# A change to a kernel

A Trainium2 kernel in raw Bass. Each change is traced through the code before it is run; then its result is given, and at the end why.

## The inputs

The reference program's inputs, by name, type and shape:

~~~text
L0_attn_a_x: float32 [8, 512, 128]
L0_attn_a_W_in: float32 [128, 128]
L0_attn_a_Kx: float32 [64, 1, 3]
L0_attn_a_Kz: float32 [64, 1, 3]
L0_attn_a_W_xproj: float32 [24, 64]
L0_attn_a_W_dt: float32 [64, 8]
L0_attn_a_b_dt: float32 [64]
L0_attn_a_A_log: float32 [64, 8]
L0_attn_a_D: float32 [64]
L0_attn_a_W_out: float32 [128, 128]
L0_attn_b_Wq: float32 [128, 128]
L0_attn_b_bq: float32 [128]
L0_attn_b_Wk: float32 [128, 128]
L0_attn_b_bk: float32 [128]
L0_attn_b_Wv: float32 [128, 128]
L0_attn_b_bv: float32 [128]
L0_attn_b_Wo: float32 [128, 128]
L0_attn_b_bo: float32 [128]
L0_ffn_w_router: float32 [128, 8]
L0_ffn_w_gating: float32 [128, 8]
L0_ffn_w_gate: float32 [8, 128, 512]
L0_ffn_w_up: float32 [8, 128, 512]
L0_ffn_w_down: float32 [8, 512, 128]
~~~

## The kernel

This version passes the check below. Parts that the changes do not touch are left out, as marked.

~~~python
import contextlib
import numpy as np
import concourse.bass as bass
from concourse import mybir
from concourse.alu_op_type import AluOpType as ALU
F32 = mybir.dt.float32
F32R = mybir.dt.float32r
ACT = mybir.ActivationFunctionType
AX = mybir.AxisListType.X
B, L, D = 8, 512, 128
P = 128
TT = L // P
INNER, DSTATE, DTRANK = 64, 8, 8
KT = INNER * DSTATE // P
HEADS, HD = 16, 8
CHUNK, LEFT = 10, 25
QT = 100
NQT = -(-L // QT)
KW = QT + LEFT + 1
E, F = 8, 512
NCH = E * F // P
CPE = F // P
LAG = 4
HH_SSM, HH_ATT = (0, 1, 2, 3), (0, 1, 2, 3)
EDGE_PACE = 1.5
FORM_SSM, FORM_ATT = "tanh", "tanh"
EPS = 1e-5
NEG = -1e30
_COLS = {}
DBG = {}
def _layout():
    at = 0
    for name, n in (("w_bc", 16), ("w_dtx", 128), ("w_dt", 128), ("w_q", 128), ("w_k", 128), ("w_v", 128),
                    ("w_in", 128), ("k_conv", 3),
                    ("b_dt", 1), ("a_log", KT), ("d_skip", 1), ("w_out_y", 128), ("w_out_z", 128),
                    ("w_route", 2 * E), ("b_q", 4), ("b_k", 4),
                    ("b_v", 128), ("w_o", 128), ("b_o", 128), ("ident", 128),
                    ("mask", KW), ("sel", E), ("lo_ssm", 1), ("lo_q", 1),
                    ("lo_k", 1)):
        _COLS[name] = (at, n)
        at += n
    return at
NPACK = _layout()
NRAW = _COLS["w_in"][0]
def build(nc, x_d, pack_d, wg_d, wu_d, wd_d, out_d):
    ctx = contextlib.ExitStack()
    with ctx:
        def sb(name, shape, dt=F32):
            return ctx.enter_context(nc.sbuf_tensor(name, shape, dt))
        def sem(name):
            s = ctx.enter_context(nc.semaphore(name))
            sems.append(s)
            return s
        sems = []
        pack = sb("pack", [P, NPACK - NRAW])
        def pk(name):
            at, n = _COLS[name]
            return pack[:, at - NRAW:at - NRAW + n] if at >= NRAW else raw[:, at:at + n]
# ... lines 59 to 70 left out
        x1 = sb("x1", [P, TT, D])
        x2 = sb("x2", [P, TT, D])
# ... lines 73 to 95 left out
        xb2, zb, delta, tot, cv, sxT = (arena[:, i, :] for i in range(6))
        btile, ctile = arena[:, 6, :], arena[:, 7:9, :]
        dec = arena[:, 4:6, :]
# ... lines 99 to 101 left out
        NU = 8 * KW
# ... lines 103 to 113 left out
        XW = L + 2
# ... lines 115 to 120 left out
        pg = [ctx.enter_context(nc.psum_tensor(f"pg{i}", [P, L], F32)) for i in range(3)]
        pu = [ctx.enter_context(nc.psum_tensor(f"pu{i}", [P, L], F32)) for i in range(2)]
        pd = ctx.enter_context(nc.psum_tensor("pd", [P, L], F32))
        side_ps = [ctx.enter_context(nc.psum_tensor(f"ps{i}", [P, L], F32)) for i in range(2)]
        packed, raw_loaded, res_loaded, stored = sem("packed"), sem("raw_loaded"), sem("res_loaded"), sem("stored")
# ... lines 126 to 139 left out
        bx_done, dec_exp, scan_done = sem("bx_done"), sem("dec_exp"), sem("scan_done")
        y_part, y_done = sem("y_part"), sem("y_done")
        x_hi, q_lo_m, ones_set = sem("x_hi"), sem("q_lo_m"), sem("ones_set")
        s_max, s_sub, s_exp, x2_bias = sem("s_max"), sem("s_sub"), sem("s_exp"), sem("x2_bias")
        act_step, dve_step, pool_step = sem("act_step"), sem("dve_step"), sem("pool_step")
        class Chain:
            def __init__(self, eng, s):
                self.eng, self.s, self.n = eng, s, 0
            def count(self, ins):
                self.n += 1
                ins.then_inc(self.s, 1)
            def wait(self):
                self.eng.wait_ge(self.s, self.n)
            def __call__(self, ins):
                self.count(ins)
                self.wait()
        class Banks:
            def __init__(self):
                self.n = {}
                self.sf = {}; self.sr = {}
            def take(self, pe, name):
                u = self.n[name] = len(self.n)
                self.sf[u] = DBG.get("pe")
                if u >= 2:
                    pe.wait_ge(bank_free[u % 2], u // 2)
                return side_ps[u % 2]
            def ps(self, name):
                return side_ps[self.n[name] % 2]
            def fill(self, ins, name):
                ins.then_inc(bank_full[self.n[name] % 2], 1)
            def wait(self, eng, name):
                u = self.n[name]
                eng.wait_ge(bank_full[u % 2], u // 2 + 1)
            def free(self, ins, name):
                self.sr[self.n[name]] = DBG.get("cur")
                ins.then_inc(bank_free[self.n[name] % 2], 1)
            def wait_free(self, eng, name):
                u = self.n[name]
                eng.wait_ge(bank_free[u % 2], u // 2 + 1)
        def split3(out, w, x_parts, first=True, last=True):
            nc.tensor.matmul(out, w[0], x_parts[0], start=first, stop=False)
            nc.tensor.matmul(out, w[0], x_parts[1], start=False, stop=False)
            return nc.tensor.matmul(out, w[1], x_parts[0], start=False, stop=last)
        def pairs(rows_d):
            return rows_d.rearrange("(i r) l d -> i r l d", r=2)
        def rows(x):
            return x[:, :, :].rearrange("p t d -> p (t d)")
# ... lines 187 to 190 left out
        def norm_dve(dve, link, kind, k, x, xn):
            stats, rstd_done, out = ln_sems[kind]
            for t in range(TT):
                link.count(nc.vector.bn_stats(bn6[:, t, :], x[:, t, :]))
            link.wait()
            for t in range(TT):
                nc.vector.bn_aggr(mv[:, t, :], bn6[:, t, :]).then_inc(stats, 1)
            yield 1
            dve.wait_ge(rstd_done, k + 1)
            for t in range(TT):
                nc.vector.tensor_scalar(xn[:, t, :], x[:, t, :], mv[:, t, 0:1], rstd[:, t:t + 1],
                                        ALU.subtract, ALU.mult).then_inc(out, 1)
        def norm_pool(pool, link, kind, k):
            stats, rstd_done, _ = ln_sems[kind]
            pool.wait_ge(stats, TT * (k + 1))
            link(nc.gpsimd.tensor_scalar(rstd[:, :], mv[:, :, 1], EPS, None, ALU.add))
            nc.gpsimd.tensor_tensor(rstd[:, :], rstd[:, :], half[:, :], ALU.pow).then_inc(rstd_done, 1)
        def norm_pe(pe, b, kind, k, name, xn):
            ps = b.take(pe, name)
            pe.wait_ge(ln_sems[kind][2], TT * (k + 1))
            for t in range(TT):
                last = nc.tensor.transpose(ps[:, t * P:(t + 1) * P], xn[:, t, :], ident)
            b.fill(last, name)
        class Finish:
            @staticmethod
            def programs():
                return dict(pe=Finish.pe, dve=Finish.dve)
            @staticmethod
            def pe(pe, link, b, ph, k):
                yield ph.o
                name = (ph, "fin")
                ps = b.take(pe, name)
                if not ph.first:
                    pe.wait_ge(ffn_ready, ph.m)
                for t in range(TT):
                    last = nc.tensor.transpose(ps[:, t * P:(t + 1) * P], ffn_out[:, t * P:(t + 1) * P], ident)
                b.fill(last, name)
            @staticmethod
            def dve(dve, link, b, ph, k):
                yield ph.o
                name, (src, dst) = (ph, "fin"), ph.fin
                b.wait(dve, name)
                b.free(nc.vector.tensor_tensor(rows(dst), b.ps(name)[:, :], rows(src), ALU.add), name)
                b.wait_free(dve, name)
        class Head:
            @staticmethod
            def programs():
                return dict(pe=Head.pe, act=Head.act, dve=Head.dve, pool=Head.pool)
            @staticmethod
            def at(ph):
                return ph.t_head
            @staticmethod
            def pe(pe, link, b, ph, k):
                t0, slot = ph.t_head, ph.slot
                yield t0 + 2
                norm_pe(pe, b, "ffn_ln", k, (ph, "ln2"), xn_arena)
                yield t0 + 4
                name = (ph, "route")
                ps = b.take(pe, name)
                pe.wait_ge(fx_f32, k + 1)
                for t in range(TT):
                    last = nc.tensor.matmul(ps[:, t * 2 * E:(t + 1) * 2 * E], fx[slot][:, t * P:(t + 1) * P],
                                            pk("w_route"), start=True, stop=True)
                b.fill(last, name)
                yield t0 + 7, 1
                name = (ph, "mixT")
                ps = b.take(pe, name)
                pe.wait_ge(mix_ready, k + 1)
                for t in range(TT):
                    last = nc.tensor.transpose(ps[0:2 * E, t * P:(t + 1) * P], cwhl[:, t, :], ident)
                b.fill(last, name)
            @staticmethod
            def act(act, link, b, ph, k):
                t0, slot = ph.t_head, ph.slot
                yield t0 + 3
                b.wait(act, (ph, "ln2"))
                ps = b.ps((ph, "ln2"))
                nc.scalar.copy(fx[slot][:, :], ps[:, :]).then_inc(fx_f32, 1)
                nc.scalar.copy(fxh[slot][:, :], ps[:, :]).then_inc(fx_hi, 1)
                yield t0 + 5
                b.wait_free(act, (ph, "route"))
                nc.scalar.activation(lg[:, :, 0, :], lg[:, :, 0, :], ACT.Exp).then_inc(route_exp, 1)
                nc.scalar.activation(lg[:, :, 1, :], lg[:, :, 1, :], ACT.Exp, scale=10.0).then_inc(route_exp, 1)
                yield t0 + 7, 1
                b.wait(act, (ph, "mixT"))
                b.free(nc.scalar.copy(cwT[slot], b.ps((ph, "mixT"))[0:2 * E, :]), (ph, "mixT"))
            @staticmethod
            def dve(dve, link, b, ph, k):
                t0, slot = ph.t_head, ph.slot
                yield t0
                for s in norm_dve(dve, link, "ffn_ln", k, ph.x_out, xn_arena):
                    yield t0 + s
                yield t0 + 4
                dve.wait_ge(fx_hi, k + 1)
                b.free(nc.vector.tensor_tensor(fxl[slot][:, :], b.ps((ph, "ln2"))[:, :],
                                               fxh[slot][:, :].bitcast(F32), ALU.subtract), (ph, "ln2"))
                yield t0 + 5
                name = (ph, "route")
                b.wait(dve, name)
                lps = b.ps(name)[:, 0:TT * 2 * E].rearrange("p (t k e) -> p t k e", t=TT, k=2)
                link(nc.vector.reduce_max(lmax[:, :, :], lps, AX))
                b.free(nc.vector.tensor_tensor(lg[:, :, :, :], lps,
                                               lmax[:, :, :].unsqueeze(3).broadcast_to([P, TT, 2, E]), ALU.subtract), name)
                yield t0 + 6
                dve.wait_ge(route_exp, 2 * (k + 1))
                link(nc.vector.reduce_sum(cws[:, :, :], lg[:, :, :, :], AX))
                link(nc.vector.reciprocal(cws[:, :, :], cws[:, :, :]))
                link(nc.vector.tensor_tensor(lg[:, :, :, :], lg[:, :, :, :],
                                             cws[:, :, :].unsqueeze(3).broadcast_to([P, TT, 2, E]), ALU.mult))
                link(nc.vector.tensor_tensor(cw[:, :, :], lg[:, :, 0, :], lg[:, :, 1, :], ALU.mult))
                link(nc.vector.reduce_sum(cws[:, :, 0], cw[:, :, :], AX))
                link(nc.vector.tensor_scalar(cws[:, :, 0], cws[:, :, 0], 1e-9, None, ALU.add))
                link(nc.vector.reciprocal(cws[:, :, 1], cws[:, :, 0]))
                link(nc.vector.tensor_tensor(cw[:, :, :], cw[:, :, :],
                                             cws[:, :, 1].unsqueeze(2).broadcast_to([P, TT, E]), ALU.mult))
                link(nc.vector.tensor_copy(cwh[:, :, :], cw[:, :, :]))
                link.count(nc.vector.tensor_copy(cwhl[:, :, 0:E], cwh[:, :, :].bitcast(F32)))
                nc.vector.tensor_tensor(cwhl[:, :, E:2 * E], cw[:, :, :], cwh[:, :, :].bitcast(F32),
                                        ALU.subtract).then_inc(mix_ready, 1)
            @staticmethod
            def pool(pool, link, b, ph, k):
                yield ph.t_head
                norm_pool(pool, link, "ffn_ln", k)
        class Ssm:
            @staticmethod
            def programs():
                return dict(pe=Ssm.pe, act=Ssm.act, dve=Ssm.dve, pool=Ssm.pool)
            @staticmethod
            def pe(pe, link, b, ph, k0):
                yield 2
                norm_pe(pe, b, "ssm_ln", k0, (ph, "ln1"), xn_arena)
                yield 4
                ps = b.take(pe, (ph, "win"))
                b.wait_free(pe, (ph, "ln1"))
                b.fill(nc.tensor.matmul(ps[:, :], pk("w_in"), sxT, start=True, stop=True), (ph, "win"))
                yield 8.5
                pe.wait_ge(xs_done, k0 + 1)
                ps = b.take(pe, (ph, "dt"))
                for v in range(2):
                    last = nc.tensor.matmul(ps[:, :], wdt[v][:, :], xs, start=v == 0, stop=v == 1)
                b.fill(last, (ph, "dt"))
                for k in range(KT):
                    for w, name in ((0, (ph, "b", k)), (DSTATE, (ph, "c", k))):
                        yield 9 + 3 * k + (1.5 if w else 0)
                        ps = b.take(pe, name)
                        for v in range(2):
                            last = nc.tensor.matmul(ps[:, :],
                                                    wbc[v][:, w + 2 * k:w + 2 * k + 2, :].rearrange("p a b -> p (a b)"),
                                                    xs, start=v == 0, stop=v == 1)
                        b.fill(last, name)
                yield 25
                ps = b.take(pe, (ph, "proj"))
                pe.wait_ge(y_done, KT * (k0 + 1))
                for t in range(TT):
                    out = ps[:, t * P:(t + 1) * P]
                    nc.tensor.matmul(out, tot[:, t * P:(t + 1) * P], pk("w_out_y"), start=True, stop=False)
                    last = nc.tensor.matmul(out, zb[0:INNER, t * P:(t + 1) * P], pk("w_out_z")[0:INNER, :],
                                            start=False, stop=True)
                b.fill(last, (ph, "proj"))
            @staticmethod
            def act(act, link, b, ph, k0):
                yield 3
                b.wait(act, (ph, "ln1"))
                b.free(nc.scalar.copy(sxT, b.ps((ph, "ln1"))[:, :]), (ph, "ln1"))
                yield 6
                b.wait_free(act, (ph, "win"))
                nc.scalar.activation(xb2[0:INNER, :], cv[0:INNER, :], ACT.Silu).then_inc(silu_x, 1)
                nc.scalar.activation(xb2[INNER:P, :], cv[0:INNER, :], ACT.Silu).then_inc(silu_x, 1)
                nc.scalar.activation(zb[0:INNER, :], cv[INNER:P, :], ACT.Silu).then_inc(silu_x, 1)
                act.wait_ge(silu_x, 3 * k0 + 2)
                nc.scalar.activation(xsm, xb2, ACT.Copy, scale=pk("lo_ssm")).then_inc(xs_m, 1)
                yield 9
                b.wait_free(act, (ph, "dt"))
                link(nc.scalar.activation(delta, delta, ACT.Exp))
                yield 10
                nc.scalar.activation(delta, delta, ACT.Ln, bias=1.0).then_inc(dt_soft, 1)
                for k in range(KT):
                    yield 10 + 3 * k
                    if k >= 1:
                        act.wait_ge(scan_done, KT * k0 + k)
                    b.wait(act, (ph, "b", k))
                    b.free(nc.scalar.activation(btile, b.ps((ph, "b", k))[:, :], ACT.Tanh), (ph, "b", k))
                    yield 11 + 3 * k
                    if k >= 2:
                        act.wait_ge(y_done, KT * k0 + k - 1)
                    b.wait(act, (ph, "c", k))
                    b.free(nc.scalar.activation(ctile[:, k % 2, :], b.ps((ph, "c", k))[:, :], ACT.Tanh, scale=-1.0),
                           (ph, "c", k))
                    if k == 0:
                        yield 11.5
                        act.wait_ge(delta_done, k0 + 1)
                    if k in (0, 2):
                        yield 11 + 3 * k
                        for kk in (k, k + 1):
                            if kk >= 2:
                                act.wait_ge(y_part, KT * k0 + kk - 1)
                            nc.scalar.activation(dec[:, kk % 2, :], delta, ACT.Exp,
                                                 scale=neg_a[:, kk:kk + 1]).then_inc(dec_exp, 1)
            @staticmethod
            def dve(dve, link, b, ph, k0):
                yield 0.5
                dve.wait_ge(raw_loaded, 16 * (k0 + 1))
                for s in norm_dve(dve, link, "ssm_ln", k0, x_raw, xn_arena):
                    yield s
                yield 5
                b.wait(dve, (ph, "win"))
                ps, kc = b.ps((ph, "win")), pk("k_conv")
                link(nc.vector.tensor_scalar(cv, ps[:, :], kc[:, 1:2], None, ALU.mult))
                link(nc.vector.scalar_tensor_tensor(cv[:, 1:L], ps[:, 0:L - 1], kc[:, 0:1], cv[:, 1:L], ALU.mult, ALU.add))
                b.free(nc.vector.scalar_tensor_tensor(cv[:, 0:L - 1], ps[:, 1:L], kc[:, 2:3], cv[:, 0:L - 1],
                                                      ALU.mult, ALU.add), (ph, "win"))
                yield 7
                dve.wait_ge(xs_m, k0 + 1)
                nc.vector.tensor_tensor(xs, xb2, xsm.bitcast(F32), ALU.subtract).then_inc(xs_done, 1)
                yield 8.5
                b.wait(dve, (ph, "dt"))
                b.free(nc.vector.tensor_scalar(delta, b.ps((ph, "dt"))[:, :], pk("b_dt"), 20.0, ALU.add, ALU.min),
                       (ph, "dt"))
                yield 11
                dve.wait_ge(dt_soft, k0 + 1)
                nc.vector.tensor_scalar(delta, delta, 1e-4, 1.0, ALU.max, ALU.min).then_inc(delta_done, 1)
                for k in range(KT + 1):
                    yield 12 + 3 * k
                    if k >= 1:
                        dve.wait_ge(y_part, KT * k0 + k)
                        y = ctile[:, (k - 1) % 2, :]
                        if k == 1:
                            ins = nc.vector.scalar_tensor_tensor(tot, xb2, pk("d_skip"), y, ALU.mult, ALU.add)
                        else:
                            dve.wait_ge(y_done, KT * k0 + k - 1)
                            ins = nc.vector.tensor_tensor(tot, tot, y, ALU.add)
                        ins.then_inc(y_done, 1)
                    if k < KT:
                        d = dec[:, k % 2, :]
                        dve.wait_ge(dec_exp, KT * k0 + k + 1)
                        link(nc.vector.tensor_scalar(d, d, 1e-4, 1.0, ALU.max, ALU.min))
                        dve.wait_ge(bx_done, KT * k0 + k + 1)
                        link(nc.vector.scalar_tensor_tensor(btile, d, 1.0, btile, ALU.subtract, ALU.mult))
                        nc.vector.tensor_tensor_scan(d, d, btile, 0.0, ALU.mult, ALU.add).then_inc(scan_done, 1)
                yield 25
                b.wait(dve, (ph, "proj"))
                dve.wait_ge(res_loaded, 16 * (k0 + 1))
                b.free(nc.vector.tensor_tensor(rows(ph.x_out), b.ps((ph, "proj"))[:, :], rows(ph.x_out), ALU.add),
                       (ph, "proj"))
                b.wait_free(dve, (ph, "proj"))
            @staticmethod
            def pool(pool, link, b, ph, k0):
                yield 0.5
                norm_pool(pool, link, "ssm_ln", k0)
                for k in range(KT):
                    yield 11 + 3 * k
                    b.wait_free(pool, (ph, "b", k))
                    nc.gpsimd.tensor_tensor(btile, btile, xb2, ALU.mult).then_inc(bx_done, 1)
                    yield 13 + 3 * k
                    b.wait_free(pool, (ph, "c", k))
                    pool.wait_ge(scan_done, KT * k0 + k + 1)
                    c = ctile[:, k % 2, :]
                    nc.gpsimd.tensor_tensor(c, c, dec[:, k % 2, :], ALU.mult).then_inc(y_part, 1)
        class Pre:
            @staticmethod
            def programs():
                return dict(pe=Pre.pe, act=Pre.act, dve=Pre.dve, pool=Pre.pool)
            @staticmethod
            def pe(pe, link, b, ph, k):
                t0 = ph.t_pre
                yield t0 + 2.5
                norm_pe(pe, b, "att_ln", k, (ph, "ln3"), xn_out)
                for g in range(4):
                    yield t0 + 5 + g
                    if g == 0:
                        b.wait_free(pe, (ph, "ln3"))
                    for w, name in ((wq, (ph, "q", g)), (wk, (ph, "k", g))):
                        ps = b.take(pe, name)
                        wa = [w[v][:, g, :, :, :].rearrange("p a b c -> p (a b c)") for v in range(2)]
                        b.fill(split3(ps[:, :], wa, (axh[:, 0:L], axl[:, 0:L])), name)
            @staticmethod
            def act(act, link, b, ph, k):
                t0 = ph.t_pre
                yield t0 + 3
                b.wait(act, (ph, "ln3"))
                nc.scalar.copy(axh[:, 0:L], b.ps((ph, "ln3"))[:, :]).then_inc(x_hi, 1)
                for g in range(4):
                    yield t0 + 5 + g
                    for j, v in enumerate("qk"):
                        b.wait(act, (ph, v, g))
                        dst = q3[:, g, :] if v == "q" else k3[:, g, 0:L]
                        nc.scalar.activation(dst, b.ps((ph, v, g))[:, :], ACT.Identity,
                                             bias=bq_lo[:, 4 * j + g:4 * j + g + 1], scale=pk("lo_" + v)).then_inc(q_lo_m, 1)
            @staticmethod
            def dve(dve, link, b, ph, k):
                t0 = ph.t_pre
                yield t0
                for s in norm_dve(dve, link, "att_ln", k, x2, xn_out):
                    yield t0 + 2 * s
                yield t0 + 3
                dve.wait_ge(x_hi, k + 1)
                b.free(nc.vector.tensor_tensor(axl[:, 0:L], b.ps((ph, "ln3"))[:, :], axh[:, 0:L].bitcast(F32),
                                               ALU.subtract), (ph, "ln3"))
                for g in range(4):
                    yield t0 + 5 + g
                    for j, v in enumerate("qk"):
                        dve.wait_ge(q_lo_m, 8 * k + 2 * g + j + 1)
                        dst = q3[:, g, :] if v == "q" else k3[:, g, 0:L]
                        b.free(nc.vector.scalar_tensor_tensor(dst, b.ps((ph, v, g))[:, :], pk("b_" + v)[:, g:g + 1],
                                                              dst.bitcast(F32), ALU.add, ALU.subtract), (ph, v, g))
            @staticmethod
            def pool(pool, link, b, ph, k):
                yield ph.t_pre
                norm_pool(pool, link, "att_ln", k)
        UNITS = [(i, p) for i in range(NQT) for p in range(2)]
        NUNIT = len(UNITS)
        def size(i):
            nq = min(QT, L - i * QT)
            left = LEFT if i else 0
            return nq, nq + left, i * QT - left, LEFT - left
        class Att:
            @staticmethod
            def programs():
                return dict(pe=Att.pe, act=Att.act, dve=Att.dve, pool=Att.pool)
            @staticmethod
            def at(ph, n):
                return ph.t_att + 0.5 + n * ph.pace
            @staticmethod
            def end(ph):
                return Att.at(ph, NUNIT + 1)
            @staticmethod
            def pe(pe, link, b, ph, k):
                at = lambda n: Att.at(ph, n)
                for half_v in range(2):
                    yield ph.t_att
                    name = (ph, "v", half_v)
                    ps = b.take(pe, name)
                    for i in range(4 * half_v, min(NQT, 4 * half_v + 4)):
                        _, nk, k0, _ = size(i)
                        nke = nk + nk % 2
                        out = ps[0:nke, (i % 4) * P:(i % 4 + 1) * P]
                        xw = [a[:, k0:k0 + nke] for a in (axh, axl)]
                        nc.tensor.matmul(out, xw[0], wv[0][:, :], start=True, stop=False)
                        nc.tensor.matmul(out, xw[1], wv[0][:, :], start=False, stop=False)
                        last = nc.tensor.matmul(out, xw[0], wv[1][:, :], start=False, stop=True)
                    b.fill(last, name)
                def scores(n):
                    i, p = UNITS[n]
                    nq, nk, k0, _ = size(i)
                    nke = nk + nk % 2
                    for rr in range(2):
                        r, name = 2 * p + rr, (ph, "s", n, rr)
                        ps = b.take(pe, name)
                        for g in range(4):
                            last = nc.tensor.matmul(ps[0:nq, g * KW:g * KW + nke],
                                                    q3[32 * r:32 * r + 32, g, i * QT:i * QT + nq],
                                                    k3[32 * r:32 * r + 32, g, k0:k0 + nke], start=True, stop=True)
                        b.fill(last, name)
                yield at(0)
                if ph.m > 0 or ph.pre:
                    b.wait_free(pe, ph.pre_ends[0])
                    b.wait_free(pe, ph.pre_ends[1])
                scores(0)
                for n in range(NUNIT):
# ... lines 550 to 570 left out
                    for rr in range(2):
                        for g in range(4):
                            h = 4 * g + 2 * p + rr
                            last = nc.tensor.matmul(ps[0:nq, (rr * 4 + g) * 9:(rr * 4 + g + 1) * 9],
                                                    pt_u[0:nk, rr, g, 0:nq], v_t[0:nk, i, h, :], start=True, stop=True)
                    b.fill(last, name)
                yield Att.end(ph) + 1
# ... lines 578 to 586 left out
                for t in range(TT):
                    last = nc.tensor.matmul(ps[:, t * P:(t + 1) * P], attT[:, t * P:(t + 1) * P], pk("w_o"),
                                            start=True, stop=True)
                b.fill(last, (ph, "proj"))
            @staticmethod
# ... lines 592 to 612 left out
            def dve(dve, link, b, ph, k):
                at = lambda n: Att.at(ph, n)
                yield ph.t_att
                link(nc.vector.memset(v_t[:, :, :, HD:HD + 1], 1.0))
                for half_v in range(2):
                    b.wait(dve, (ph, "v", half_v))
                    lo, hi = 4 * half_v, min(NQT, 4 * half_v + 4)
                    for i in range(lo, hi):
                        nk = size(i)[1]
# ... lines 622 to 647 left out
                def normalised(n):
                    i, p = UNITS[n]
                    nq = size(i)[0]
                    name = (ph, "o", n)
                    b.wait(dve, name)
                    ps = b.ps(name)[0:nq, 0:72].rearrange("p (r g e) -> p r g e", r=2, g=4)
                    link(nc.vector.reciprocal(rinv[0:nq, :, :], ps[:, :, :, HD]))
                    b.free(nc.vector.tensor_tensor(
                        att[0:nq, i, :].rearrange("p (g r e) -> p r g e", g=4, r=4)[:, 2 * p:2 * p + 2, :, :],
                        ps[:, :, :, 0:HD], rinv[0:nq, :, :].unsqueeze(3).broadcast_to([nq, 2, 4, HD]), ALU.mult), name)
# ... lines 658 to 671 left out
            def pool(pool, link, b, ph, k):
# ... lines 673 to 675 left out
                nc.gpsimd.tensor_tensor(x2[:, :, :], x2[:, :, :], pk("b_o").unsqueeze(1).broadcast_to([P, TT, D]),
                                        ALU.add).then_inc(x2_bias, 1)
                for n in range(NUNIT):
                    i, p = UNITS[n]
# ... lines 680 to 682 left out
                    for rr in range(2):
# ... lines 684 to 688 left out
                        else:
                            ins.then_inc(s_sub, 1)
        class Phase:
            def __init__(self, main=None, fin=None, ssm=False, pre=False, att=False, slot=0, x_out=None,
                         load=None, store=None, form="silu", hh_act=(), pace=2, t_pre=0, t_att=0, t_head=0):
                self.main, self.fin, self.ssm, self.pre, self.att = main, fin, ssm, pre, att
                self.slot, self.x_out, self.load, self.store = slot, x_out, load, store
                self.form, self.hh_act, self.pace = form, hh_act, pace
                self.t_pre, self.t_att, self.t_head = t_pre, t_att, t_head
                if att:
                    self.t_head = Att.end(self) + 2
            def stages(self):
                out = []
                for on, cls, k in ((self.fin, Finish, 0), (self.ssm, Ssm, self.ssm_n), (self.pre, Pre, self.pre_n - 1),
                                   (self.att, Att, self.att_n), (self.x_out is not None, Head, self.head_n)):
                    if on:
                        out.append((cls, k))
                return out
        def run_block(phases, setup=False):
# ... lines 708 to 722 left out
            NC = NCH * len(mains)
# ... lines 724 to 731 left out
            def of(c):
                return phases[c // NCH]
            def hh_eng(c):
                return "act" if c % 4 in of(c).hh_act else "dve"
            def hh_count(c):
                return sum(hh_eng(x) == hh_eng(c) for x in range(c + 1))
            def reads(c):
                n = sum(of(x).form == of(c).form for x in range(c + 1))
                return (gate_done, c + 1) if of(c).form == "silu" else (gated, n)
            def w_part(j, v):
                return (wg, wu, wd)[j // E][v][:, CPE * (j % E):CPE * (j % E + 1), :].rearrange("p a b -> p (a b)")
            def interleave(engine, eng, link, steps):
                streams = []
                def place(ph, slot):
                    slot, late = slot if isinstance(slot, tuple) else (slot, 0)
                    return NCH * ph.m + (min(slot, NCH - 1 + late) if ph.m < len(phases) - 1 else slot)
# ... lines 748 to 752 left out
                def run(c):
                    DBG["cur"] = c; DBG[engine] = c
                    while streams:
                        first = min(streams, key=lambda s: s[0])
                        if first[0] > c:
                            return
                        DBG["cur"] = first[0]; DBG[engine] = first[0]
                        slot = next(first[2], None)
                        if slot is None:
                            streams.remove(first)
                        else:
                            first[0] = max(first[0], place(first[1], slot))
# ... lines 765 to 770 left out
            with nc.Block() as block:
                @block.tensor
                def _(pe):
                    def gate_bank(use):
                        n = ring[use]
                        if n >= 3:
                            kind, x = uses[n - 3]
                            if kind == "g":
                                pe.wait_ge(*reads(x))
                            else:
                                pe.wait_ge(xe_done, x + 1)
                        return pg[n % 3]
                    def mix(e):
                        main = of(CPE * e).main
                        ps = gate_bank(("mix", e))
                        if e % E == 0 and e > 0:
                            b.wait_free(pe, (phases[e // E - 1], "mixT"))
                        nc.tensor.matmul(ps[:, :], sel[32 * main:32 * main + 2 * E, e % E:e % E + 1].broadcast_to([2 * E, P]),
                                         cwT[main], start=True, stop=True).then_inc(mix_full, 1)
                    def chunk(c):
                        if c < NC:
# ... lines 792 to 794 left out
                            ps = gate_bank(("g", c))
                            split3(ps[:, :], [w[:, c % NCH, :] for w in wg], (fxh[main][:, :], fxl[main][:, :])).then_inc(g_full, 1)
                            if c % CPE == 2 and (c + 2) % NCH:
                                mix(c // CPE + 1)
# ... lines 799 to 817 left out
                    if setup:
                        pe.wait_ge(packed, 32)
                        nc.tensor.matmul(pg[0][:, 0:P], pk("w_dtx")[0:DTRANK, :], pk("w_dt")[0:DTRANK, :],
                                         start=True, stop=True).then_inc(wdt_full, 1)
                        pe.wait_ge(w_small, 1)
                    interleave("pe", pe, None, [lambda c=c: chunk(c) for c in range(steps_n)])
                @block.sync
                def _(sp):
# ... lines 826 to 828 left out
                    for m, ph in enumerate(phases):
                        if ph.load is not None:
# ... lines 831 to 834 left out
                            if ph.fin:
                                b.wait_free(sp, (ph, "fin"))
                            sp.dma_start(ph.x_out[:, :, :], src).then_inc(res_loaded, 16)
                        if setup:
                            for j in range(3 * E):
# ... lines 840 to 846 left out
                        if ph.store is not None:
                            b.wait_free(sp, (ph, "fin"))
                            sp.dma_start(pairs(out_d)[ph.store[0]][ph.store[1]].rearrange("(t p) d -> p t d", p=P), ph.fin[1][:, :, :]).then_inc(stored, 16)
                    if counts["store"]:
                        sp.wait_ge(stored, 16 * counts["store"])
                @block.scalar
                def _(act):
                    link = Chain(act, act_step)
                    def expert_hi(e):
                        act.wait_ge(xe_done, e + 1)
                        if e >= 2:
                            act.wait_ge(u_full, CPE * (e - 1))
                        nc.scalar.copy(xeh[:, e % 2, :], xe[:, :]).then_inc(xeh_done, 1)
                    def chunk(c):
                        if (c - LAG) % NCH == 0 and c >= NCH:
                            out_of(c // NCH - 1)
                        if c < NC:
# ... lines 864 to 867 left out
                            if of(c).form == "silu":
                                nc.scalar.activation(h_b[:, c % 3, :], ps[:, :], ACT.Silu).then_inc(gate_done, 1)
                            else:
                                nc.scalar.activation(h_b[:, c % 3, :], ps[:, :], ACT.Tanh, scale=0.5).then_inc(gate_done, 1)
                            if c % CPE == 3 and (c + 1) % NCH:
# ... lines 873 to 882 left out
                    def out_of(m):
                        act.wait_ge(down_done, NCH * (m + 1))
                        if phases[m].fin:
                            b.wait(act, (phases[m], "fin"))
                        scale = 1.0 if phases[m].form == "silu" else 0.5
                        nc.scalar.mul(ffn_out[:, :], pd[:, :], scale).then_inc(ffn_ready, 1)
                    def split_w(j):
                        act.wait_ge(w_loaded[j % 3], 16 * (j // 3 + 1))
                        nc.scalar.copy(w_part(j, 0), h_b[:, j % 3, :]).then_inc(w_hi, 1)
                    if setup:
                        act.wait_ge(w_prep, 1)
                        link(nc.scalar.activation(neg_a[:, :], neg_a[:, :], ACT.Exp, scale=-1.0))
                        nc.scalar.activation(neg_a[:, :], neg_a[:, :], ACT.Ln, bias=1.0).then_inc(w_prep, 1)
                    steps = [lambda j=j: split_w(j) for j in range(3 * E)] if setup else [lambda c=c: chunk(c) for c in range(steps_n)]
                    interleave("act", act, link, steps)
                @block.vector
                def _(dve):
                    link = Chain(dve, dve_step)
                    def expert_in(e):
                        dve.wait_ge(mix_full, e + 1)
                        if e >= 1:
                            dve.wait_ge(xel_done, e)
                        nc.vector.tensor_tensor(xe[:, :], pg[ring[("mix", e)] % 3][:, :], fx[of(CPE * e).main][:, :],
                                                ALU.mult).then_inc(xe_done, 1)
                    def chunk(c):
                        d = c - 1
                        if 0 <= d < NC and of(d).form == "tanh":
                            h = h_b[:, d % 3, :]
                            dve.wait_ge(gate_done, d + 1)
                            nc.vector.scalar_tensor_tensor(h, h, 1.0, pg[ring[("g", d)] % 3][:, :], ALU.add,
                                                           ALU.mult).then_inc(gated, 1)
                        if 0 <= d < NC:
                            h = h_b[:, d % 3, :]
                            dve.wait_ge(*reads(d))
                            dve.wait_ge(u_full, d + 1)
                            nc.vector.tensor_tensor(h, pu[d % 2][:, :], h, ALU.mult).then_inc(h_done, 1)
                        if c < NC and c % CPE == 2 and (c + 2) % NCH:
                            expert_in(c // CPE + 1)
# ... lines 921 to 929 left out
                    def split_w(j):
                        dve.wait_ge(w_hi, j + 1)
                        nc.vector.tensor_tensor(w_part(j, 1), h_b[:, j % 3, :], w_part(j, 0).bitcast(F32),
                                                ALU.subtract).then_inc(w_lo, 1)
                    def small_weights():
                        def both(dst, src):
                            link(nc.vector.tensor_copy(dst[0], src))
                            link(nc.vector.tensor_tensor(dst[1], src, dst[0].bitcast(F32), ALU.subtract))
                        dve.wait_ge(packed, 32)
                        link(nc.vector.tensor_scalar(mv[:, 0:TT, 0], pk("a_log"), -1.0, None, ALU.mult))
                        nc.vector.tensor_tensor(neg_a[:, :], mv[:, 0:TT, 0], pk("a_log"), ALU.max).then_inc(w_prep, 1)
                        for w, name in ((wq, "w_q"), (wk, "w_k")):
                            src = pk(name).rearrange("p (g h e) -> p g h e", g=4, h=4)
                            for g in range(4):
                                both([v[:, g, :, :, :] for v in w],
                                     src[:, g, :, :].unsqueeze(2).broadcast_to([P, 4, 4, HD]))
                        both([w[:, :] for w in wv], pk("w_v"))
                        both([w[:, :, :] for w in wbc], pk("w_bc").unsqueeze(2).broadcast_to([P, 2 * DSTATE, INNER]))
                        link(nc.vector.tensor_copy(sel[:, :], pk("sel")[0:32 + 2 * E, :]))
                        dve.wait_ge(wdt_full, 1)
                        link(nc.vector.tensor_copy(xe[:, 0:P], pg[0][:, 0:P]))
                        both([w[:, :] for w in wdt], xe[:, 0:P])
                        for j, v in enumerate("qk"):
                            link(nc.vector.tensor_scalar(bq_lo[:, 4 * j:4 * j + 4], pk("b_" + v), pk("lo_" + v), None, ALU.mult))
                        dve.wait_ge(w_prep, 2)
                        link(nc.vector.scalar_tensor_tensor(neg_a[:, :], pk("a_log"), 0.0, neg_a[:, :], ALU.max, ALU.add))
                        nc.vector.tensor_scalar(neg_a[:, :], neg_a[:, :], -1.0, -1e-4, ALU.mult, ALU.add).then_inc(w_small, 1)
                        dve.wait_ge(w_small, 1)
                    if setup:
                        small_weights()
                    steps = [lambda j=j: split_w(j) for j in range(3 * E)] if setup else [lambda c=c: chunk(c) for c in range(steps_n)]
                    interleave("dve", dve, link, steps)
                @block.gpsimd
                def _(pool):
                    link = Chain(pool, pool_step)
                    def expert_lo(e):
                        pool.wait_ge(xeh_done, e + 1)
                        nc.gpsimd.tensor_tensor(xel[:, e % 2, :], xe[:, :], xeh[:, e % 2, :].bitcast(F32),
                                                ALU.subtract).then_inc(xel_done, 1)
                    def chunk(c):
                        if c < NC and c % CPE == 3 and (c + 1) % NCH:
                            expert_lo(c // CPE + 1)
                        d = c - 2
                        if 0 <= d < NC:
                            pool.wait_ge(hh_done[hh_eng(d)], hh_count(d))
                            nc.gpsimd.tensor_tensor(hl_b[:, d % 3, :], h_b[:, d % 3, :], hh_b[:, d % 3, :].bitcast(F32),
                                                    ALU.subtract).then_inc(hl_done, 1)
                        yield
                        if c < NC and c % NCH == 0:
                            expert_lo(c // CPE)
                    if setup:
                        link(nc.gpsimd.memset(half[:, :], -0.5))
                        for buf in (axh[:, L:XW], axl[:, L:XW], k3[:, :, L:XW]):
                            link(nc.gpsimd.memset(buf.bitcast(F32), 0.0))
                    interleave("pool", pool, link, [lambda c=c: chunk(c) for c in range(steps_n)])
            for name, u in b.n.items():
                if u >= 2 and b.sr[u - 2] is not None and b.sr[u - 2] > b.sf[u]:
                    print("BANK", name[1:], "at", b.sf[u], "old read at", b.sr[u - 2], [n[1:] for n, v in b.n.items() if v == u - 2])
            nc.all_engine_barrier()
            nums = sorted(s.num for s in sems)
            nc.gpsimd.sem_clear(range(nums[0], nums[-1] + 1))
            nc.all_engine_barrier()
        T_SSM, T_ATT = dict(t_head=25), dict(t_att=0.5)
        def ssm_phase(load):
            return Phase(main=0, fin=(x1, x2), ssm=True, pre=True, slot=1, x_out=x1, load=load, t_pre=17,
                         hh_act=HH_SSM, form=FORM_SSM, **T_SSM)
        def att_phase(store):
            return Phase(main=1, fin=(x3, x3), att=True, slot=0, x_out=x3, store=store, hh_act=HH_ATT, form=FORM_ATT,
                         **T_ATT)
        run_block([Phase(ssm=True, slot=0, x_out=x2, load=(0, 0), **T_SSM)], setup=True)
        run_block([Phase(main=0, ssm=True, slot=1, x_out=x1, load=(0, 1), hh_act=HH_SSM, form=FORM_SSM, **T_SSM),
                   Phase(main=1, fin=(x2, x2), pre=True, att=True, slot=0, x_out=x3, t_pre=6, t_att=15, pace=EDGE_PACE,
                         hh_act=HH_ATT, form=FORM_ATT)])
        with nc.Fori(0, B // 2 - 1) as j:
            run_block([ssm_phase((j + 1, 0)), att_phase((j, 0)), ssm_phase((j + 1, 1)), att_phase((j, 1))])
        run_block([Phase(main=0, fin=(x1, x2), pre=True, att=True, slot=1, x_out=x1, t_pre=1, t_att=10, pace=EDGE_PACE,
                         hh_act=HH_ATT, form=FORM_ATT),
                   Phase(main=1, fin=(x3, x3), store=(B // 2 - 1, 0))])
        run_block([Phase(fin=(x1, x1), store=(B // 2 - 1, 1))])
def _pack(w):
    out = np.zeros((P, NPACK), np.float32)
    def put(name, a):
        at, n = _COLS[name]
        a = np.asarray(a)
        out[:a.shape[0], at:at + a.shape[1]] = a
    a_ = "L0_attn_a_"
    b_ = "L0_attn_b_"
    w_x = w[a_ + "W_xproj"]
    put("w_in", w[a_ + "W_in"].T)
    put("w_bc", np.concatenate([w_x[DTRANK:].T] * 2, 0))
    put("w_dtx", np.concatenate([w_x[:DTRANK]] * 2, 1))
    put("w_dt", np.concatenate([w[a_ + "W_dt"].T] * 2, 1))
    put("k_conv", np.concatenate([w[a_ + "Kx"][:, 0, :], w[a_ + "Kz"][:, 0, :]], 0))
    put("b_dt", np.concatenate([w[a_ + "b_dt"]] * 2)[:, None])
    put("a_log", w[a_ + "A_log"].reshape(INNER, KT, 2).transpose(2, 0, 1).reshape(P, KT))
    put("d_skip", w[a_ + "D"][:, None])
    w_out = w[a_ + "W_out"].T
    put("w_out_y", np.concatenate([w_out[:INNER]] * 2, 0))
    put("w_out_z", w_out[INNER:])
    put("w_route", np.concatenate([w["L0_ffn_w_router"], w["L0_ffn_w_gating"]], 1))
    put("w_q", w[b_ + "Wq"].T)
    put("w_k", w[b_ + "Wk"].T)
    for v in "qk":
        put("b_" + v, np.repeat(w[b_ + "b" + v].reshape(4, 4, 1, HD), 4, 2).reshape(4, P).T)
# ... lines 1034 to 1047 left out
def kernel(**inputs):
    import concourse.bacc as bacc
    from concourse.bass_utils import run_bass_kernel_spmd as run
    w = {k: np.asarray(v) for k, v in inputs.items()}
    arrays = {"x": w["L0_attn_a_x"], "pack": _pack(w), "w_gate": w["L0_ffn_w_gate"],
              "w_up": w["L0_ffn_w_up"], "w_down": w["L0_ffn_w_down"]}
    nc = bacc.Bacc("TRN2", target_bir_lowering=False, num_devices=1)
    aps = [nc.dram_tensor("in_" + n, a.shape, F32, kind="ExternalInput").ap() for n, a in arrays.items()]
    out = nc.dram_tensor("out", (B, L, D), F32, kind="ExternalOutput").ap()
    build(nc, *aps, out)
    r = run(nc, [{"in_" + n: np.ascontiguousarray(a) for n, a in arrays.items()}], core_ids=[0])
    return r.results[0]["out"]
~~~

## The check

Each version is built for the chip and then run in the instruction-level simulator with its race detector on. The run must end, and the outputs must be finite and agree with the reference within bounds. A version can fail by a data race, a semaphore race, a deadlock, NaN or inf, wrong values, a read of memory that it has not written, or a refusal by the build. The simulator fills memory that was never written with NaN and refuses most reads of bytes that still belong to an earlier tile. The race detector takes semaphore waits and drains, with what follows from them, as order. Queue order serves between TensorE's matmuls and transposes, except in the row-tile case below; on another engine it does not order a compute instruction's write after an earlier compute instruction's read, whatever the distance. It also counts as data races, when nothing orders them, two engines on one PSUM bank and 32-partition quadrant, reads included; two matmuls from different row tiles of one tiling mode into one bank and quadrant; and two Pool instructions in which different Q7 cores both read or both write the same 16 partitions, the cores being counted from each operand's start partition. A wait on an engine's compute instruction covers its earlier compute instructions. Most reads of SBUF or PSUM bytes last written under another tensor's name are refused, padding included.

## Change 1, to the kernel above

~~~diff
--- before.py
+++ after.py
@@ -989,7 +989,7 @@
             nums = sorted(s.num for s in sems)
             nc.gpsimd.sem_clear(range(nums[0], nums[-1] + 1))
             nc.all_engine_barrier()
-        T_SSM, T_ATT = dict(t_head=25), dict(t_att=0.5)
+        T_SSM, T_ATT = dict(t_head=24), dict(t_att=0.5)
         def ssm_phase(load):
             return Phase(main=0, fin=(x1, x2), ssm=True, pre=True, slot=1, x_out=x1, load=load, t_pre=17,
                          hh_act=HH_SSM, form=FORM_SSM, **T_SSM)
~~~

### Trace

1. The diff has one hunk. `T_SSM` changes from `dict(t_head=25)` to `dict(t_head=24)`, so every phase built with `**T_SSM` places its `Head` streams one slot earlier. That touches the PE, ACT, DVE and Pool order around slots 24 to 32, the buffers `ph.x_out` (x2 in the first block, x1 later), `bn6`, `mv`, `rstd` and `xn_arena`, and the side banks named "ln2", "route" and "mixT". `T_ATT` is unchanged.

2. How does a slot become queue order? `place` gives `NCH * ph.m + slot`, a plain slot being clamped at `NCH - 1` = 31 for all but the last phase; NCH = 8*512/128 = 32, so 24 and 25 are not clamped. `run` takes `min(streams, key=lambda s: s[0])`, and on a tie `min` returns the earlier entry. `stages()` lists Ssm before Head. Part of `interleave` is left out (lines 748 to 752, 765 to 770), so list order is taken from `stages()`; the slot comparison itself is printed.

3. DVE queue of the first block, `Phase(ssm=True, slot=0, x_out=x2, load=(0, 0), **T_SSM)`. `Ssm.dve` yields 0.5, 1, 5, 7, 8.5, 11, then `12 + 3 * k` for k = 0..4: 12, 15, 18, 21, 24, and last 25. `Head.dve` yields t0 = 24, then t0 + 1 = 25, 28, 29, 30.
   At 24 the k = 4 trip of Ssm adds the last `y` into `tot` and yields 25. Head still stands at 24, which is below 25, so Head's first body runs next. With the old 25, both stood at 25 and Ssm went first.

4. What does that Head body do? `norm_dve` issues four `nc.vector.bn_stats(bn6[:, t, :], x[:, t, :])` with x = `ph.x_out` = x2, then `link.wait()`, then four `bn_aggr`. No wait comes before the first `bn_stats` in this generator.
   Only afterwards, at 25, does Ssm issue `b.wait(dve, (ph, "proj"))`, `dve.wait_ge(res_loaded, 16 * (k0 + 1))` and the `tensor_tensor` that writes `rows(ph.x_out)`.

5. Who writes x2 before that? `sp.dma_start(ph.x_out[:, :, :], src).then_inc(res_loaded, 16)`. The question is whether another wait of DVE orders this transfer before the `bn_stats`. Earlier DVE waits include `raw_loaded`, `packed`, `w_hi`, `w_small`, `xs_m`, `dt_soft`, `dec_exp`, `bx_done` and `y_part`. `raw_loaded` and `w_hi` (behind `w_loaded`) descend from other DMAs; the remainder come from compute instructions.
   The Trainium skill's DMA page says two DMAs, even on one queue, are not ordered and that the full completion semaphore is the ordering available. Another transfer's semaphore thus proves nothing about x2. The only printed wait on `res_loaded` is the DVE one at slot 25, now behind the read. The DMA write of x2 and the DVE read of x2 are unordered.

6. Is the later write after that read also unordered? `link.wait()` sits after the `bn_stats` loop and covers all four through `dve_step`, so the proj add cannot start before the statistics are read. That pair is ordered; the fault is the DMA against the read.

7. What would the numbers be if the transfer had landed? `mv` would hold mean and variance of the bare residual, while at 25 Ssm goes first on the tie and adds the projection, and then Head's `tensor_scalar` normalises the new x2 with stale statistics. The layer norm feeding the router and experts would be wrong by far more than rounding. So a value fault lies behind the race.

8. Loop phases: `ssm_phase` has x_out=x1 with t_head 24 and m = 0 or 2, so slots 24 and 88. The same order holds, with `sp.dma_start` into x1 behind `b.wait_free(sp, (ph, "fin"))` and no DVE wait on `res_loaded` before `bn_stats`. The race repeats there.

9. Other engines. PE: proj is taken at 25 and "ln2" at 26, so the side banks are still taken in that order. Pool: Ssm's last step is at 13 + 9 = 22, then `norm_pool` at 24 waits on `stats`, which DVE raises at 24 without needing Pool again; no cycle. `xn_arena` is written at 25 after DVE has waited for proj's `bank_full`. These places hold.

10. Weighing: the missing order between the residual DMA and the early `bn_stats` exists on every schedule and appears already in the first block. Wrong statistics come second, visible only in a final comparison. Unwritten x2 is possible only if the load were very late, which is unlikely by slot 24. The forecast is a data race on x2.

Verdict before the run: it fails with a data race (chance of passing: 3 in 100).

### Result

The version failed with a data race.

~~~text
RaceCondition: Single-core race (core 0)
READ(x1) without proper synchronization with prior op WRITE(x1) that updates res_loaded to 16, but this READ only waited on res_loaded >= 0 since its last clear or decrement (16 increments before that are not counted). The prior op is SDMA packets on HWDGE queue of SP (qSPDynamicHW) engines 0,1,2,3,4,5,6,7,8,9,10,11,12,13,14,15 (#29 on engine 0).
Prior Instruction I-1938 :  SP DMACopy out=[dt.float32@x1_set:[[512, 128], [128, 4], [1, 128]]] in=[dt.float32@in_x_set+65536:[[128, 128], [16384, 4], [1, 128]]] queue=qSPDynamicHW mode=Copy oob_is_err=True cce_op=AluOpType.bypass single_packet=False ant_dge_precooked=True  update:S[res_loaded]+=16
Current Instruction I-2737 : DVE BNStats out=[dt.float32@bn6_set:[[24, 128], [1, 6]]] in=[dt.float32@x1_set:[[512, 128], [1, 128]]]  update:S[dve_step]++1
~~~

## Trying a fix

Steps 3 to 5 and 8 found it: DVE BNStats I-2737 reads x1 with `res_loaded` >= 0, against DMACopy I-1938. For Ssm phases the repair must issue `bn_stats` behind the projection add at slot 25; delaying only this body keeps `t_head=24` and Att heads.

~~~diff
--- before.py
+++ after.py
@@ -278,5 +278,5 @@
             def dve(dve, link, b, ph, k):
                 t0, slot = ph.t_head, ph.slot
-                yield t0
+                yield t0 + (1 if ph.ssm else 0)
                 for s in norm_dve(dve, link, "ffn_ln", k, ph.x_out, xn_arena):
                     yield t0 + s
~~~

At slot 25 Ssm precedes Head on the tie, so the `res_loaded` wait and the add come before the statistics, which also cures the stale values. Normalisation then shares slot 25, still ahead of PE's transpose at 26. Pool may block at 24 until DVE reaches 25; the printed needs of that stretch come from Pool's earlier slots. The left-out chunk lines, and buffers reused one slot earlier, carry the remaining risk. Chance of passing: 84 in 100.

The patched version passed the check.

The run confirms that the race is gone; it was not run on a chip. This cures the fault: projection add, then statistics, now also hold for the values. It gives up the earlier slot of the DVE statistics in Ssm phases; the other Head bodies keep theirs. "must issue `bn_stats` behind the projection add at slot 25" fixes the slot too firmly: the add could move to 24 with PE's projection. "Steps 3 to 5 and 8 found it" goes too far: they found the mechanism, but placed it in the first block and in the loop, while the report comes from the block between them.

## Why change 1 failed

The deciding rule is the one that step 5 takes from the DMA page: data counts as landed once the full completion count has arrived.

Before the change both streams stood at 25, and Ssm, listed first, won the tie, so its `res_loaded` wait and its add preceded the statistics.

A chip would be harmed: even with x1 landed, the statistics would be those of the residual before the projection is added.

The trace in hindsight. Steps 3 and 4 decided it: slot 24 against 25, and `bn_stats` without a wait.

Step 5 is false in "Another transfer's semaphore thus proves nothing about x2": the DMA page says the increment lands only after every earlier write from that SDMA engine. The setup block issues its weight loads after the x2 load, and DVE waits on `w_hi` behind `w_loaded`, so x2 was likely covered there, and "The DMA write of x2 and the DVE read of x2 are unordered" likely falls with it; the weight-load lines are left out. Step 5 also errs in "the remainder come from compute instructions": `packed`, which DVE waits to 32, is by that count likely a DMA semaphore too, though its loads are left out.

Step 10 is false in "appears already in the first block" and "a data race on x2": the report names x1, and its source offset 65536 is 512*128, batch 1, which is `load=(0, 1)` in the second block.

No run compared the values that step 7 foretells: the failing run stopped at the race. No run of the failing version reported step 8's race in the loop. Step 2 leaned on unseen `interleave` lines.

To carry over. When a stream's start slot moves earlier in an interleaved queue, compare it with the slot of the other stream's step that holds the only wait for the shared buffer, ties included. Before naming the first block to fail, check whether a later transfer's full semaphore, on the same queue and the same SDMA engines, already covers the load.
